# A change to a kernel

A Trainium2 kernel in Tile for eight cores. Each change is traced through the code before it is run; then its result is given, and at the end why.

## The inputs

From the reference program:

~~~python
kernel_name = 'mk_seq_preln_d2_jaxref_r8_64d589'
~~~

The reference program's inputs, by name, type and shape, before any split over the cores:

~~~text
L0_attn_x: bfloat16 [4, 1024, 128]
L0_attn_q_heads: bfloat16 [128, 128]
L0_attn_k_heads: bfloat16 [128, 128]
L0_attn_v_heads: bfloat16 [128, 128]
L0_attn_output_proj: bfloat16 [128, 128]
L0_ffn_Wfc_s: bfloat16 [128, 512]
L0_ffn_bfc_s: bfloat16 [512]
L0_ffn_Wproj_s: bfloat16 [512, 128]
L0_ffn_bproj_s: bfloat16 [128]
L0_ffn_Wr: bfloat16 [128, 8]
L0_ffn_Wfc: bfloat16 [8, 128, 512]
L0_ffn_bfc: bfloat16 [8, 512]
L0_ffn_Wproj: bfloat16 [8, 512, 128]
L0_ffn_bproj: bfloat16 [8, 128]
L1_attn_Wq: bfloat16 [128, 16, 64]
L1_attn_Wkv_down: bfloat16 [128, 32]
L1_attn_Wk_up: bfloat16 [32, 16, 64]
L1_attn_Wv_up: bfloat16 [32, 16, 64]
L1_attn_Wout: bfloat16 [16, 64, 128]
L1_ffn_gate_w: bfloat16 [16, 128]
L1_ffn_expert_bias: bfloat16 [16]
L1_ffn_w_gate: bfloat16 [16, 128, 128]
L1_ffn_w_up: bfloat16 [16, 128, 128]
L1_ffn_w_down: bfloat16 [16, 128, 128]
L1_ffn_shared_gate_w: bfloat16 [128, 128]
L1_ffn_shared_up_w: bfloat16 [128, 128]
L1_ffn_shared_down_w: bfloat16 [128, 128]
~~~

## The kernel

This version passes the check below. Parts that the changes do not touch are left out, as marked.

~~~python
import math
import ml_dtypes
import numpy as np
import concourse.bass as bass
import concourse.tile as tile
from concourse import mybir
from concourse.libnrt import PhysicalAddress
from concourse.replica_groups import get_dma_mask_from_physical, logical_to_physical_core_id
BF = mybir.dt.bfloat16
F32 = mybir.dt.float32
AF = mybir.ActivationFunctionType
OP = mybir.AluOpType
# ... lines 13 to 24 left out
def _consts():
    ident = np.eye(128)
# ... lines 27 to 35 left out
    blob = np.concatenate([ident, e.reshape(128, -1), bsel.reshape(128, -1), row0], 1)
# ... lines 37 to 48 left out
def kernel(tc, ins, outs):
# ... lines 50 to 56 left out
    thr_d = nc.inline_tensor(np.ascontiguousarray(pos.reshape(8, 128, 1)), name="c_thr")
    key_d = nc.inline_tensor(np.ascontiguousarray(pos.reshape(1, 1024)), name="c_key")
    rmh_d = nc.inline_tensor(np.repeat(np.eye(16, dtype=np.float32), 8, 0), name="c_rmh")
    scratch = [nc.dram_tensor(n, sh, dt) for n, sh, dt in (
# ... lines 61 to 65 left out
    with (
        tc.sbuf_pool(name="const", bufs=1) as cp,
        tc.tile_pool(name="pS", bufs=2, space=PSUM) as pS,
        tc.tile_pool(name="pY", bufs=1, space=PSUM) as pY,
        tc.tile_pool(name="pM", bufs=2, space=PSUM) as pM,
        nc.allow_low_precision(reason="bf16 matmul operands"),
    ):
        work_pool = tc.sbuf_pool(name="work", bufs=1)
        wp = work_pool.__enter__()
# ... lines 75 to 84 left out
        ident = cp.tile([128, 128], BF, name="ident")[:]
# ... lines 86 to 94 left out
        nc.scalar.dma_start(out=ident, in_=blob_d[:, 0:128])
# ... lines 96 to 154 left out
        def layernorm(xin, T, xn, tag):
# ... lines 156 to 161 left out
                nc.vector.bn_aggr(out=mv[:, t, :], in_=st[:, t, :])
            nc.vector.tensor_scalar(out=ve[:], in0=mv[:, :, 1], scalar1=1e-5, scalar2=None, op0=OP.add)
            nc.gpsimd.tensor_tensor(out=rs[:], in0=ve[:], in1=mhalf[:, 0:T], op=OP.pow)
            for t in range(T):
                nc.vector.tensor_scalar(out=xn[:, t, :], in0=xin[:, t, :], scalar1=mv[:, t, 0:1],
                                        scalar2=rs[:, t:t + 1], op0=OP.subtract, op1=OP.mult)
        def misc(shape, dt=F32):
            return pM.tile(shape, dt, name="misc", tag="misc")
        wqu = cp.tile([128, 128], BF, name="wqu")
# ... lines 171 to 177 stand in the diff
        qv0 = cp.tile([128, 2, 4, 512], BF, name="qv0")
        def ln0(hf):
            js = slice(4 * hf, 4 * hf + 4)
            T = 4
            xin, xn = xall[:, js, :], xn0[:, js, :]
            st = wp.tile([128, T, 6], F32, name=f"sta{hf}")
            mv = wp.tile([128, T, 2], F32, name=f"mva{hf}")
            ve = wp.tile([128, T], F32, name=f"vea{hf}")
# ... lines 186 to 193 left out
            nc.vector.tensor_scalar(out=ve[:], in0=mv[:, :, 1], scalar1=1e-5, scalar2=None, op0=OP.add)
            nc.gpsimd.tensor_tensor(out=rs[:], in0=ve[:], in1=mhalf[:, 0:T], op=OP.pow)
            yield
            for t in range(T):
                nc.vector.tensor_scalar(out=xn[:, t, :], in0=xin[:, t, :], scalar1=mv[:, t, 0:1],
                                        scalar2=rs[:, t:t + 1], op0=OP.subtract, op1=OP.mult)
            yield
        def p0_t(hf):
            tp = misc([128, 4, 128], BF)
            for j in range(4):
                nc.tensor.transpose(tp[:, j, :], xn0[:, 4 * hf + j, :], ident)
# ... lines 205 to 210 left out
        def p0_q(hf, mm, v, qp=None, cp_=None):
            qp = misc([128, 512])[:] if qp is None else qp
            for k in range(2):
                nc.tensor.matmul(qp[:, 256 * k:256 * k + 256].rearrange("p (j c) -> p j c", j=4), lhsT=wqm[:, v, 2 * mm + k, :],
                                 rhs=xn0T[:, 4 * hf:4 * hf + 4, 0:64], start=(k == 0), stop=(k == 1), skip_group_check=True)
            (cp_ or nc.vector.tensor_copy)(out=qv0[:, v, 2 * mm:2 * mm + 2, 256 * hf:256 * hf + 256],
                                           in_=qp.rearrange("p (k c) -> p k c", k=2))
        def p0_v(hf):
            vp = misc([128, 4, 128])
            for j in range(4):
                nc.tensor.matmul(vp[:, j, :], lhsT=xn0T[:, 4 * hf + j, :], rhs=wkv0[:, 1, :], start=(j == 0), stop=(j == 3),
                                 skip_group_check=True)
            nc.vector.tensor_copy(out=v0[:, 4 * hf:4 * hf + 4, :], in_=vp[:])
        def wom_build():
            wTp = misc([128, 128], BF)
            nc.tensor.transpose(wTp[:], w4[:, 3, :], ident)
            nc.vector.tensor_copy(out=woT[:], in_=wTp[:])
            for m in range(4):
                nc.vector.tensor_scalar(out=wom[:, m, :], in0=woT[:], scalar1=rm[:, m:m + 1], scalar2=None, op0=OP.mult)
        l1 = ln0(1)
        with tc.manual_schedule(engines={mybir.EngineType.PE, mybir.EngineType.DVE}):
# ... lines 232 to 239 left out
            for i in range(2):
                nc.tensor.transpose(wTp[:, i, :], w4[:, i, :], ident)
# ... lines 242 to 253 left out
            p0_k(0, pY.tile([128, 512], F32, name="kp", tag="SS")[:], nc.scalar.copy)
            p0_q(0, 0, 0, pS.tile([128, 512], F32, name="sp", tag="S")[:])
            p0_q(0, 0, 1, pS.tile([128, 512], F32, name="sp", tag="S")[:], nc.scalar.copy)
            wTp = misc([128, 2, 128], BF)
            nc.tensor.transpose(wTp[:, 0, :], w4[:, 2, :], ident)
# ... lines 259 to 262 left out
        x2 = [wp.tile([128, 2, 128], F32, name=f"x2_{q}") for q in range(2)]
        xn1T = [wp.tile([128, 256], BF, name=f"xn1T_{q}") for q in range(2)]
        gate0 = [wp.tile([128, 2, 8], F32, name=f"gate0_{q}") for q in range(2)]
        gT = [wp.tile([128, 2, 128], BF, name=f"gT_{q}") for q in range(2)]
        xn2T = [wp.tile([128, 256], BF, name=f"xn2T_{q}") for q in range(2)]
        qv1 = cp.tile([128, 2, 4, 512], BF, name="qv1")
        Lt = cp.tile([128, 8, 2, 64], BF, name="Lt")
        Ln = cp.tile([128, 8, 32], BF, name="Ln")
        Lt2 = Lt[:].rearrange("p j s c -> p j (s c)")
# ... lines 272 to 282 stand in the diff
        wvo = cp.tile([128, 4, 128], BF, name="wvo")
        wkv4 = cp.tile([128, 4, 32], BF, name="wkv4")
        gwT = cp.tile([128, 16], F32, name="gwT")
        wgT, wuT, wdT = [cp.tile([128, 17, 128], BF, name=f"wT{i}") for i in range(3)]
        def late():
            for q in range(2):
                nc.gpsimd.memset(gpad[q][:], 0.0)
                nc.gpsimd.memset(gpad[q][:, :, 0:1], 1.0)
            nc.vector.tensor_copy(out=identf[:], in_=ident)
# ... lines 292 to 297 left out
        def prep_a():
            nc.vector.tensor_copy(out=wrf[:], in_=wr[:])
            tp = misc([128, 8, 128], BF)
            for a in range(8):
                nc.tensor.transpose(tp[:, a, :], wq1[:, 128 * a:128 * a + 128], ident)
            nc.vector.tensor_copy(out=wqT[:], in_=tp[:])
        def prep_b():
            tp = misc([128, 2, 8, 32], BF)
            for i, w in enumerate((wku, wvu)):
                for a in range(8):
                    nc.tensor.transpose(tp[:, i, a, :], w[:, 128 * a:128 * a + 128], ident[0:32, 0:32])
            nc.vector.tensor_copy(out=wkuT[:], in_=tp[:])
        def prep_c(b):
            f = misc([128, 8, 32])
            for a in range(8):
                nc.tensor.matmul(f[:, a, :], lhsT=wqT[64 * b:64 * b + 64, a, :], rhs=wkuT[64 * b:64 * b + 64, 0, a, :],
                                 start=(a == 0), stop=(a == 7), skip_group_check=True)
            nc.vector.tensor_copy(out=wf1[:, b].rearrange("d (a b) c -> d a b c", b=2)[:, :, b, :], in_=f[:])
        def prep_d(b):
            f = misc([128, 4, 128])
            for a in range(8):
                h = 2 * a + b
                g, r = h // 4, h % 4
                nc.tensor.matmul(f[32 * r:32 * r + 32, g, :], lhsT=wkuT[64 * b:64 * b + 64, 1, a, :], rhs=wou[64 * b:64 * b + 64, a, :],
                                 start=(g == 0), stop=(g == 3), skip_group_check=True, tile_position=(64 * b, 32 * r))
            for r in (b, b + 2):
                nc.vector.tensor_copy(out=wvo[32 * r:32 * r + 32], in_=f[32 * r:32 * r + 32])
        def prep_e():
            nc.vector.tensor_copy(out=wkv4[:], in_=wkv[:].unsqueeze(1).to_broadcast([128, 4, 32]))
            tp = misc([128, 16], BF)
            nc.tensor.transpose(tp[:], gw[:], ident[0:16, 0:16])
            nc.vector.tensor_copy(out=gwT[:], in_=tp[:])
        def prep_f(tl, o, a, n):
            tp = misc([128, 8, 128], BF)
            for k in range(n):
                nc.tensor.transpose(tp[:, k, :], tl[:, a + k, :], ident)
# ... lines 334 to 338 left out
        def norm(st, s, SSr, ysb, yn):
            hi, lo = SSr
            R = misc([128, 2, 256])
            for gl in range(2):
                for k, rr in enumerate((hi, lo)):
                    nc.tensor.matmul(R[:, gl, :], lhsT=BSEL[:, 2 * s + gl, :], rhs=rr[:], start=(gl == 0 and k == 0),
                                     stop=(k == 1), skip_group_check=True)
            nc.vector.tensor_tensor(out=yn[:, 2 * s:2 * s + 2, :], in0=ysb[s][:], in1=R[:], op=OP.mult)
        def oproj(yn, wo, xres, xout):
            op_ = misc([128, 2, 128])
            for t in range(2):
                for g in range(4):
                    nc.tensor.matmul(op_[:, t, :], lhsT=yn[:, g, t:256:2], rhs=wo[:, g, :], start=(t == 0 and g == 0),
                                     stop=(g == 3), skip_group_check=True)
            nc.vector.tensor_tensor(out=xout[:], in0=op_[:], in1=xres, op=OP.add)
        def rec_of(SS, qt):
            src = SS
            if qt == 0:
                src = wp.tile([128, 256], F32, name="ssb", tag="ssb", bufs=2)
                nc.vector.tensor_copy(out=src[:], in_=SS[:])
            rec = wp.tile([128, 256], F32, name="rec", tag="rec", bufs=2)
            nc.vector.reciprocal(out=rec[:], in_=src[:])
            hi = wp.tile([128, 256], BF, name="rhi", tag="rhi", bufs=2)
            nc.vector.tensor_copy(out=hi[:], in_=rec[:])
            lo = wp.tile([128, 256], BF, name="rlo", tag="rlo", bufs=2)
            nc.vector.tensor_tensor(out=lo[:], in0=rec[:], in1=hi[:], op=OP.subtract)
            return hi, lo
        def post(L, qt, SSr, ysb):
# ... lines 367 to 375 left out
            def c3():
# ... lines 377 to 381 left out
                else:
                    (nc.scalar.copy if qt else nc.vector.tensor_copy)(out=xn3T[qt][:].rearrange("d (t p) -> d t p", t=2), in_=tp[:])
                st["xf"] = wp.tile([128, 2, 128], F32, name="xf", tag="xf", bufs=2)
                nc.vector.tensor_copy(out=st["xf"][:], in_=tp[:])
            def c4():
                ne = (8, 16)[L]
                lp = misc([128, 2, ne])
                for t in range(2):
                    nc.tensor.matmul(lp[:, t, :], lhsT=st["xf"][:, t, :], rhs=(wrf, gwT)[L][:], start=(t == 0), stop=(t == 1),
                                     skip_group_check=True)
                (router0, router1)[L](qt, lp)
            def c5():
                if L == 0:
                    tp = misc([128, 2, 128], BF)
                    for t in range(2):
                        nc.tensor.transpose(tp[:, t, :], gpad[qt][:, t, :], ident)
                    nc.vector.tensor_copy(out=gT[qt][:], in_=tp[:])
                else:
                    tp = misc([16, 2, 128], BF)
                    for t in range(2):
                        nc.tensor.transpose(tp[:, t, :], gp1[qt][:, t, :], ident)
                    nc.vector.tensor_copy(out=gT1[qt][:].rearrange("e (t p) -> e t p", t=2), in_=tp[:])
            return [c0, c1, c2, c3, c4, c5]
        def router0(qt, lp):
            lg = wp.tile([128, 2, 8], F32, name="lg", tag="lg", bufs=2)
            nc.vector.tensor_copy(out=lg[:], in_=lp[:])
            m8 = wp.tile([128, 2, 8], F32, name="m8", tag="m8", bufs=2)
            for t in range(2):
                nc.vector.max(out=m8[:, t, :], in_=lg[:, t, :])
            df = wp.tile([128, 2, 4], F32, name="df", tag="df", bufs=2)
            nc.vector.tensor_tensor(out=df[:, :, 0:1], in0=m8[:, :, 0:1], in1=m8[:, :, 1:2], op=OP.subtract)
            nc.scalar.activation(df[:, :, 1:2], df[:, :, 0:1], AF.Tanh, scale=0.5)
            nc.vector.tensor_scalar(out=df[:, :, 2:3], in0=df[:, :, 1:2], scalar1=-0.5, scalar2=0.5, op0=OP.mult, op1=OP.add)
            ga = wp.tile([128, 2, 8], F32, name="ga", tag="ga", bufs=4)
            for t in range(2):
                nc.vector.tensor_scalar(out=ga[:, t, :], in0=lg[:, t, :], scalar1=m8[:, t, 0:1], scalar2=df[:, t, 1:2],
                                        op0=OP.is_ge, op1=OP.mult)
            gb = wp.tile([128, 2, 8], F32, name="gb", tag="gb", bufs=4)
            for t in range(2):
                nc.vector.tensor_scalar(out=gb[:, t, :], in0=lg[:, t, :], scalar1=m8[:, t, 1:2], scalar2=df[:, t, 2:3],
                                        op0=OP.is_ge, op1=OP.mult)
            nc.vector.tensor_tensor(out=gate0[qt][:], in0=ga[:], in1=gb[:], op=OP.add)
            nc.vector.tensor_copy(out=gpad[qt][:, :, 1:9], in_=gate0[qt][:])
        def router1(qt, lp):
            sc = wp.tile([128, 4, 2, 16], F32, name="sc", tag="sc", bufs=2)
            nc.scalar.activation(sc[:, 0], lp[:], AF.Tanh, scale=0.5)
            nc.vector.tensor_scalar(out=sc[:, 1], in0=sc[:, 0], scalar1=0.5, scalar2=0.5, op0=OP.mult, op1=OP.add)
            nc.vector.tensor_tensor(out=sc[:, 2], in0=sc[:, 1], in1=ebias[:].unsqueeze(1).to_broadcast([128, 2, 16]), op=OP.add)
            m8 = wp.tile([128, 2, 12], F32, name="m81", tag="m81", bufs=2)
            for t in range(2):
                nc.vector.max(out=m8[:, t, 0:8], in_=sc[:, 2, t, :])
                nc.vector.scalar_tensor_tensor(out=sc[:, 3, t, :], in0=sc[:, 2, t, :], scalar=m8[:, t, 7:8], in1=sc[:, 1, t, :],
# ... lines 434 to 441 stand in the diff
        def at(n, fn):
            bg.setdefault(n, []).append(fn)
        def attn_items(L, kT, qv, vsl, scale):
            state = {}
            ysbs = {}
            for qt in range(2):
                nb = len(UNITS[qt])
                for s in range(2):
                    for bi, units in enumerate(UNITS[qt]):
                        stp = {}
                        for p in range(2):
                            def pre(qt=qt, s=s, units=units, p=p):
                                S = pS.tile([128, 2, 512], F32, name="S", tag="S")
                                off = 0
                                for (j, qo, n) in units:
                                    for rl in range(2):
                                        nc.tensor.matmul(
# ... lines 459 to 461 left out
                                            start=True, stop=(j < 4 * qt), skip_group_check=True)
                                    if j >= 4 * qt:
                                        for rl in range(2):
                                            hs = slice(64 * rl, 64 * rl + 64)
                                            nc.tensor.matmul(
                                                S[:, rl, off:off + 2 * n].rearrange("a (g n) -> a g n", g=2)[:, :, 0:64],
                                                lhsT=mneg[hs, :], rhs=ident[hs, hs].unsqueeze(1).to_broadcast([64, 2, 64]),
                                                start=False, stop=True, skip_group_check=True)
                                    off += 2 * n
                                return S
                            def act(S, qt=qt, units=units, p=p, stp=stp):
                                tot = sum(2 * n for _, _, n in units)
                                P = wp.tile([128, 2, 512], BF, name="P", tag="P", bufs=6)
                                nc.scalar.activation(P[:, :, 0:tot], S[:, :, 0:tot], AF.Exp, scale=scale)
                                stp[p] = P
                            def pst(qt=qt, s=s, units=units, bi=bi, nb=nb, stp=stp, n=len(items) + 0):
                                if bi == 0:
                                    state["Y"] = pY.tile([128, 2, 256], F32, name="Y", tag="Y")
                                    if s == 0:
                                        state["SS"] = pY.tile([128, 256], F32, name="SS", tag="SS")
                                Y, SS = state["Y"], state["SS"]
                                off = 0
                                for ui, (j, qo, n_) in enumerate(units):
                                    first = bi == 0
                                    last = bi == nb - 1 and ui == len(units) - 1
                                    for r in range(4):
                                        nc.tensor.matmul(
                                            Y[32 * r:32 * r + 32, :, qo:qo + n_], lhsT=vsl(j, r),
                                            rhs=stp[r % 2][:, r // 2, off:off + 2 * n_].rearrange("a (g n) -> a g n", g=2),
                                            start=first, stop=last, skip_group_check=True, tile_position=(0, 32 * r))
                                    for gl in range(2):
                                        for r in range(4):
                                            rt = (r + 2) % 4
                                            nc.tensor.matmul(
                                                SS[32 * rt:32 * rt + 32, qo:qo + n_], lhsT=E[:, 2 * s + gl, :],
                                                rhs=stp[r % 2][:, r // 2, off + gl * n_:off + gl * n_ + n_],
                                                start=first and s == 0 and gl == 0, stop=last and s == 1 and gl == 1,
                                                skip_group_check=True, tile_position=(0, 32 * rt))
                                    off += 2 * n_
                                if bi == nb - 1:
                                    y = wp.tile([128, 2, 256], F32, name="ysb", tag="ysb", bufs=4)
                                    (nc.scalar.copy if qt * s else nc.vector.tensor_copy)(out=y[:], in_=Y[:])
                                    ysbs[qt, s] = y
                                    if s == 1:
                                        SSr = rec_of(SS, qt)
                                        cl = post(L, qt, SSr, [ysbs[qt, 0], ysbs[qt, 1]])
                                        offs = ((5, 7, 9, 13, 15, 21) if L == 0 else (4, 6, 7, 11, 13, 16)) if qt == 0 else ((3, 4, 5, 7, 9, 13) if L == 0 else (3, 4, 5, 7, 8, 10))
                                        for o_, c in zip(offs, cl):
                                            at(cur[0] + o_, c)
                            items.append((pre, act, pst if p == 1 else None))
        cur = [0]
        def ffn0_items():
            for qt in range(2):
                stt = {}
                order = [1, 2, 3, 4, 5, 6, 7, 8, 0]
                for k, e in enumerate(order):
                    hold = {}
                    def pre(qt=qt, e=e):
                        F = pS.tile([128, 4, 256], F32, name="F", tag="S")
                        for hc in range(4):
                            nc.tensor.matmul(F[:, hc, :], lhsT=wfc[:, e, hc:512:4], rhs=xn1T[qt][:], start=(hc % 2 == 0),
                                             stop=True, skip_group_check=True)
                        return F
                    def act(F, hold=hold):
                        h = wp.tile([128, 4, 256], BF, name="h", tag="h", bufs=3)
                        nc.scalar.activation(h[:], F[:], AF.Gelu_apprx_tanh)
                        hold["h"] = h
                    def pst(qt=qt, e=e, k=k, hold=hold, stt=stt):
                        h = hold["h"]
                        if k % 2 == 0:
                            tg = ("Y", "SS")[(k // 2) % 2]
                            stt["o"] = pY.tile([128, 2, 2, 128], F32, name="o" + tg, tag=tg)
                        o = stt["o"]
                        for t in range(2):
                            for hc in range(4):
                                nc.tensor.matmul(o[:, t, k % 2, :], lhsT=h[:, hc, 128 * t:128 * t + 128], rhs=wpj[:, e, hc, :],
                                                 start=(k % 2 == 0 and t == 0 and hc == 0), stop=(hc == 3 and e > 0),
                                                 skip_group_check=True)
                            if e == 0:
                                nc.tensor.matmul(o[:, t, k % 2, :], lhsT=gT[qt][:, t, :], rhs=bpj[:], start=False, stop=True,
                                                 skip_group_check=True)
                        if k % 2 == 1:
                            for t in range(2):
                                for kk in range(2):
                                    ee = e - 1 + kk
                                    nc.vector.scalar_tensor_tensor(
                                        out=x2[qt][:, t, :], in0=o[:, t, kk, :], scalar=gate0[qt][:, t, ee - 1:ee],
                                        in1=(x1 if ee == 1 else x2)[qt][:, t, :], op0=OP.mult, op1=OP.add)
                        if e == 0:
                            nc.vector.tensor_tensor(out=x2[qt][:], in0=o[:, :, 0, :], in1=x2[qt][:], op=OP.add)
                            xn = ln_chain(x2[qt], f"c{qt}", BF)
                            offs = (3, 4, 5, 6, 7) if qt == 0 else (3, 5, 7, 7, 9)
                            for o_, c in zip(offs, (lambda: mid_a(qt, xn), lambda: mid_b(qt), lambda: mid_q(qt, 0),
                                                    lambda: mid_q(qt, 1), lambda: keys1(xo1[qt], 1, qt))):
                                at(cur[0] + o_, c)
                    items.append((pre, act, pst))
        def mid_a(qt, xn):
            tp = misc([128, 2, 128], BF)
            for t in range(2):
                nc.tensor.transpose(tp[:, t, :], xn[:, t, :], ident)
            (nc.vector.tensor_copy if qt else nc.scalar.copy)(out=xn2T[qt][:].rearrange("d (p t) -> d t p", t=2), in_=tp[:])
# ... lines 563 to 565 left out
        def mid_q(qt, gg):
            for v in range(2):
                qp = misc([128, 2, 256])
                for k in range(2):
                    g = 2 * gg + k
                    nc.tensor.matmul(qp[:, k, :], lhsT=wf1[:, v, 4 * g:4 * g + 4, :].rearrange("d r c -> d (r c)"), rhs=xn2T[qt][:],
                                     start=(k == 0), stop=(k == 1), skip_group_check=True)
                dst = qv1[:, v, 2 * gg:2 * gg + 2, 256 * qt:256 * qt + 256]
                if qt == 0 and v == 0:
                    nc.scalar.copy(out=dst, in_=qp[:])
                else:
                    nc.vector.tensor_copy(out=dst, in_=qp[:])
        def keys1(src, side, qt):
            m_ = misc([128, 512])
            lp, np_ = m_[:, 0:256], m_[:, 256:384].rearrange("p (j c) -> p j c", j=4)
            hs = slice(64 * side, 64 * side + 64)
            nc.tensor.matmul(lp, lhsT=wkv4[:].rearrange("d r c -> d (r c)"), rhs=src[:], start=True, stop=True, skip_group_check=True)
            for j in range(4):
                nc.tensor.matmul(np_[hs, j, :], lhsT=src[:, 64 * j:64 * j + 64], rhs=wkv[:],
                                 start=False, stop=(j == 3), skip_group_check=True, tile_position=(0, 64 * side))
            cp_ = nc.scalar.copy if qt == 0 else nc.vector.tensor_copy
            cp_(out=Lt[:, 4 * qt:4 * qt + 4, side, :], in_=lp.rearrange("p (j c) -> p j c", c=64))
# ... lines 588 to 611 stand in the diff
                n //= 2
                nc.vector.tensor_tensor(out=a[:, 0:n], in0=a[:, 0:n], in1=a[:, n:2 * n], op=OP.max)
            nc.vector.tensor_reduce(out=dst, in_=a[:, 0:n], axis=mybir.AxisListType.X, op=OP.max)
        def sqchunk(m):
            if m == 0:
# ... lines 617 to 624 stand in the diff
        def sq_q0():
            qp = misc([128, 512])
            for hf in range(2):
                nc.tensor.matmul(qp[:, 256 * hf:256 * hf + 256].rearrange("p (j c) -> p j c", j=4), lhsT=wqu[:],
                                 rhs=xn0T[:, 4 * hf:4 * hf + 4, 0:64], start=(hf == 0), stop=True, skip_group_check=True)
            nc.scalar.square(out=sqq[:], in_=qp[:])
        def blockmax(k, rhs, dst):
            bp = misc([128, 512])
            nc.tensor.matmul(bp[:], lhsT=b832[:, 128 * k:128 * k + 128], rhs=rhs, start=True, stop=True)
            nc.vector.tensor_reduce(out=dst, in_=bp[:], axis=AXX, op=OP.max)
        def squares(src, tag):
# ... lines 636 to 642 stand in the diff
        held = {}
        def st_a():
            held["k"] = squares(kT0[:].rearrange("p a b -> p (a b)"), "k")
        def st_b():
            blockmax(0, sqq[:], fl[:, 0:1])
            blockmax(0, held["k"][:, 0:512], tmx[:, 0:1])
        def st_c():
            blockmax(0, held["k"][:, 512:1024], tmx[:, 1:2])
            join(0, 1)
# ... lines 652 to 660 left out
        def verdict():
# ... lines 662 to 666 left out
            nc.vector.tensor_tensor(out=bs[:, 0, :], in0=recvf[:, :, 0], in1=recvf[:, :, 1], op=OP.mult)
            nc.vector.tensor_tensor(out=bs[:, 1, :], in0=bp[:], in1=recvf[:, :, 3], op=OP.mult)
# ... lines 669 to 674 left out
            nc.vector.tensor_reduce(out=cs[:], in_=cp_[:], axis=mybir.AxisListType.X, op=OP.add)
# ... lines 676 to 693 left out
        def ffn1_items():
            for qt in range(2):
                stt = {}
                for k in range(9):
                    def pre(qt=qt, es=ES[k]):
                        G = pS.tile([128, 2, 2, 256], F32, name="G", tag="S")
                        for i, w in enumerate((wgT, wuT)[0:1 + qt]):
                            for ei, e in enumerate(es):
                                nc.tensor.matmul(G[:, i, ei, :], lhsT=w[:, e, :], rhs=xn3T[qt][:], start=(ei == 0), stop=True,
                                                 skip_group_check=True)
                        return G
                    def act(G, qt=qt, k=k, es=ES[k], stt=stt):
                        ne = len(es)
                        sg = wp.tile([128, 2, 256], BF, name="sg", tag="sg", bufs=4)
                        nc.scalar.activation(sg[:, 0:ne, :], G[:, 0, 0:ne, :], AF.Silu)
                        hh = wp.tile([128, 2, 256], BF, name="hh", tag="hh", bufs=4)
                        if qt == 0:
                            nc.vector.tensor_tensor(out=hh[:, 0:ne, :], in0=u0[:, es[0]:es[-1] + 1, :], in1=sg[:, 0:ne, :], op=OP.mult)
# ... lines 712 to 730 stand in the diff
                        nc.vector.tensor_tensor(out=yb[qt][:].rearrange("p (t d) -> p t d", t=2), in0=stt["acc"][:],
# ... lines 732 to 740 stand in the diff
        nc.gpsimd.memset(ones1[:], 1.0)
        nc.gpsimd.memset(recvf[:], 0.0)
        with tc.collective(replica_groups=groups, shared_outs=[xo1[0][:], xo1[1][:], recv[:], recvf[:]], sems=5) as cc:
            def send_pair(qt):
                for arm in tc.SwitchCoreId([POOL], n=256):
                    me = arm.logical
                    ph = logical_to_physical_core_id(me ^ 1, arm.node_id_4)
                    pa = PhysicalAddress.from_phys(ph, node_id=arm.node_id_4)
# ... lines 749 to 778 left out
            attn_items(1, Lt2, qv1, lambda j, r: Ln[:, j, :], 0.125)
            ffn1_items()
            NA = 40
            at(0, lambda: p0_v(0))
            at(2, lambda: (p0_q(0, 1, 0), p0_q(0, 1, 1)))
            at(0, lambda: next(l1))
            at(0, late)
            at(2, lambda: p0_t(1))
            at(4, lambda: p0_k(1))
            at(6, lambda: (p0_q(1, 0, 0), p0_q(1, 0, 1)))
            at(8, lambda: p0_v(1))
            at(8, wom_build)
            at(10, lambda: (p0_q(1, 1, 0), p0_q(1, 1, 1)))
            fill += [prep_a, prep_b, lambda: prep_c(0), lambda: prep_c(1), lambda: prep_d(0), lambda: prep_d(1), prep_e]
# ... lines 793 to 799 stand in the diff
            at(95, send_flags)
            at(108, verdict)
            with tc.manual_schedule(engines={mybir.EngineType.PE}):
                tiles = {0: items[0][0](), 1: items[1][0]()}
                N = len(items)
                for n in range(N):
                    cur[0] = n
                    pre, act, pst = items[n]
                    act(tiles.pop(n))
                    if n + 2 < N:
                        tiles[n + 2] = items[n + 2][0]()
                    if pst:
# ... lines 812 to 819 stand in the diff
                        elif 58 + 10 <= n < 98 and fill2:
                            work += [fill2.pop(0) for _ in range(min(1, len(fill2)))]
                    with tc.high_priority(offset=PRI):
                        for fn in hot:
                            fn()
                    for fn in work:
                        fn()
                    if n == NA + 17:
                        assert not fill
                while lagq:
                    cur[0] += 1
                    lagq.pop(0)()
                while bg:
                    for fn in bg.pop(min(bg)):
                        fn()
# ... lines 835 to 837 left out
        with tc.If(okv < 2048):
            _safe_path(tc, ins, out, dict(
                wkv0=wkv0, wqu=wqu, woT=woT, wfc=wfc, wpj=wpj, bpj=bpj, wrf=wrf, gwT=gwT, wf1=wf1, wkv=wkv, wvo=wvo, wgT=wgT, wuT=wuT,
                wdT=wdT, ident=ident, identf=identf, ebias=ebias, mhalf=mhalf), scratch, (thr_d, key_d, rmh_d), pS, pM, cp)
def _safe_path(tc, ins, out, W, scratch, consts, pS, pM, cp):
# ... lines 843 to 845 left out
    ident, identf = W["ident"], W["identf"]
    AX = mybir.AxisListType.X
    x = ins["L0_attn_x"]
    with tc.sbuf_pool(name="fbc", bufs=1) as fc, tc.sbuf_pool(name="fb", bufs=1) as fp:
        def misc(shape, dt=F32):
            return pM.tile(shape, dt, name="misc", tag="misc")
# ... lines 852 to 858 left out
        def ln(xin, dt):
# ... lines 860 to 865 left out
            nc.vector.tensor_scalar(out=rs[:], in0=mv[:, 1:2], scalar1=1e-5, scalar2=None, op0=OP.add)
            nc.gpsimd.tensor_tensor(out=rs[:], in0=rs[:], in1=W["mhalf"][:, 0:1], op=OP.pow)
            nc.vector.tensor_scalar(out=xn[:], in0=xin, scalar1=mv[:, 0:1], scalar2=rs[:], op0=OP.subtract, op1=OP.mult)
            return xn
        def tr(xn, dst, f32=False):
            tp = misc([128, 128], F32 if f32 else BF)
            nc.tensor.transpose(tp[:], xn, identf[:] if f32 else ident)
            nc.vector.tensor_copy(out=dst, in_=tp[:])
            return tp
        def attn(scores, vrhs, w, scale, mk, y):
            for h in range(16):
                S = pS.tile([128, 2, 512], F32, name="fS", tag="S")
                scores(h, S)
                sb = sb_
                nc.vector.tensor_tensor(out=sb[:], in0=S[:].rearrange("p a b -> p (a b)"), in1=mk[:], op=OP.add)
# ... lines 881 to 884 left out
                nc.scalar.activation(P[:].rearrange("p a b -> p (a b)"), sb[:], AF.Exp, scale=scale, accum_out=m[:, 1:2])
                nc.vector.reciprocal(out=m[:, 2:3], in_=m[:, 1:2])
                tp = misc([128, 8, 128], BF)
                for j in range(8):
                    nc.tensor.transpose(tp[:, j, :], P[:, j, :], ident)
# ... lines 890 to 894 left out
                nc.vector.tensor_scalar(out=y[:, h * w:h * w + w], in0=o[:], scalar1=m[:, 2:3], scalar2=None, op0=OP.mult)
        def causal(i):
# ... lines 897 to 899 left out
            nc.vector.tensor_scalar(out=mk[:], in0=keyi[:], scalar1=th[:], scalar2=-1e30, op0=OP.is_gt, op1=OP.mult)
            return mk
        def loads(pairs):
            for dst, src in pairs:
                nc.sync.dma_start(out=dst, in_=src)
# ... lines 905 to 921 left out
        with tc.For_i(0, 4, 1) as b:
# ... lines 923 to 925 left out
            with tc.For_i(0, 8, 1) as i:
# ... lines 927 to 935 left out
                def sc0(h, S):
                    qh = fp.tile([128, 128], BF, name="fqh")
                    nc.vector.tensor_scalar(out=qh[:], in0=qT[:], scalar1=rmh[:, h:h + 1], scalar2=None, op0=OP.mult)
# ... lines 939 to 947 left out
                nc.vector.tensor_tensor(out=x1[:], in0=op_[:], in1=xt[:], op=OP.add)
# ... lines 949 to 957 left out
                m8 = fp.tile([128, 8], F32, name="fm8")
                nc.vector.max(out=m8[:], in_=lg[:])
                df = fp.tile([128, 4], F32, name="fdf")
                nc.vector.tensor_tensor(out=df[:, 0:1], in0=m8[:, 0:1], in1=m8[:, 1:2], op=OP.subtract)
                nc.scalar.activation(df[:, 1:2], df[:, 0:1], AF.Tanh, scale=0.5)
                nc.vector.tensor_scalar(out=df[:, 2:3], in0=df[:, 1:2], scalar1=-0.5, scalar2=0.5, op0=OP.mult, op1=OP.add)
                ga = fp.tile([128, 8], F32, name="fga")
                nc.vector.tensor_scalar(out=ga[:], in0=lg[:], scalar1=m8[:, 0:1], scalar2=df[:, 1:2], op0=OP.is_ge, op1=OP.mult)
                gb = fp.tile([128, 8], F32, name="fgb")
                nc.vector.tensor_scalar(out=gb[:], in0=lg[:], scalar1=m8[:, 1:2], scalar2=df[:, 2:3], op0=OP.is_ge, op1=OP.mult)
                gt = fp.tile([128, 8], F32, name="fgt")
                nc.vector.tensor_tensor(out=gt[:], in0=ga[:], in1=gb[:], op=OP.add)
# ... lines 970 to 976 left out
                for e in (1, 2, 3, 4, 5, 6, 7, 8, 0):
                    F = pS.tile([128, 4, 128], F32, name="fF", tag="S")
                    for hc in range(4):
                        nc.tensor.matmul(F[:, hc, :], lhsT=W["wfc"][:, e, hc:512:4], rhs=xb[:], start=(hc == 0), stop=True,
                                         skip_group_check=True)
# ... lines 982 to 986 left out
                    if e:
                        nc.vector.scalar_tensor_tensor(out=x2[:], in0=o[:], scalar=gt[:, e - 1:e], in1=(x1 if e == 1 else x2)[:],
                                                       op0=OP.mult, op1=OP.add)
                    else:
                        nc.tensor.matmul(o[:], lhsT=gT[:], rhs=W["bpj"][:], start=False, stop=True)
                        nc.vector.tensor_tensor(out=x2[:], in0=o[:], in1=x2[:], op=OP.add)
# ... lines 993 to 1004 left out
        with tc.For_i(0, 4, 1) as b:
# ... lines 1006 to 1008 left out
            with tc.For_i(0, 8, 1) as i:
# ... lines 1010 to 1029 left out
                nc.vector.tensor_tensor(out=x3[:], in0=op_[:], in1=x2[:], op=OP.add)
# ... lines 1031 to 1036 left out
                sc = fp.tile([128, 4, 16], F32, name="hsc")
                nc.scalar.activation(sc[:, 0], lp[:], AF.Tanh, scale=0.5)
                nc.vector.tensor_scalar(out=sc[:, 1], in0=sc[:, 0], scalar1=0.5, scalar2=0.5, op0=OP.mult, op1=OP.add)
                nc.vector.tensor_tensor(out=sc[:, 2], in0=sc[:, 1], in1=W["ebias"][:], op=OP.add)
                m8 = fp.tile([128, 10], F32, name="hm8")
                nc.vector.max(out=m8[:, 0:8], in_=sc[:, 2])
                nc.vector.scalar_tensor_tensor(out=sc[:, 3], in0=sc[:, 2], scalar=m8[:, 7:8], in1=sc[:, 1], op0=OP.is_ge, op1=OP.mult,
                                               accum_out=m8[:, 8:9])
                nc.vector.reciprocal(out=m8[:, 9:10], in_=m8[:, 8:9])
                gt = fp.tile([128, 16], F32, name="hgt")
                nc.vector.tensor_scalar(out=gt[:], in0=sc[:, 3], scalar1=m8[:, 9:10], scalar2=2.826, op0=OP.mult, op1=OP.mult)
                ya = fp.tile([128, 128], F32, name="hya")
                yo = fp.tile([128, 128], BF, name="hyo")
                for e in range(17):
                    G = pS.tile([128, 2, 128], F32, name="fG", tag="S")
                    for k, wt in enumerate((W["wgT"], W["wuT"])):
                        nc.tensor.matmul(G[:, k, :], lhsT=wt[:, e, :], rhs=xb[:], start=(k == 0), stop=True, skip_group_check=True)
                    sg = fp.tile([128, 128], BF, name="hsg")
                    nc.scalar.activation(sg[:], G[:, 0, :], AF.Silu)
                    hh = fp.tile([128, 128], BF, name="hhh")
                    nc.vector.tensor_tensor(out=hh[:], in0=G[:, 1, :], in1=sg[:], op=OP.mult)
                    o = misc([128, 128])
                    nc.tensor.matmul(o[:], lhsT=hh[:], rhs=W["wdT"][:, e, :], start=True, stop=True)
                    if e == 0:
                        nc.vector.tensor_tensor(out=ya[:], in0=o[:], in1=x3[:], op=OP.add)
                    else:
                        nc.vector.scalar_tensor_tensor(out=(yo if e == 16 else ya)[:], in0=o[:], scalar=gt[:, e - 1:e], in1=ya[:],
                                                       op0=OP.mult, op1=OP.add)
                loads([(out[bass.ds(b, 1)][0].rearrange("(j p) d -> j p d", p=128)[bass.ds(i, 1)][0], yo[:])])
~~~

## The check

Each version is built for the chip and then run in the instruction-level simulator with its race detector on. The run must end, and the outputs must be finite and agree with the reference within bounds. A version can fail by a data race, a semaphore race, a deadlock, NaN or inf, wrong values, a read of memory that it has not written, or a refusal by the build. The simulator fills memory that was never written with NaN and refuses most reads of bytes that still belong to an earlier tile. Tile gives a tile its slot at its first write; tiles of one tag take their slots in the order in which the code first writes them, while other ready work may be reordered; a deadlock over slots is found when the kernel is built. The race detector takes semaphore waits and drains, with what follows from them, as order. Queue order serves between TensorE's matmuls and transposes, except in the row-tile case below; on another engine it does not order a compute instruction's write after an earlier compute instruction's read, whatever the distance. It also counts as data races, when nothing orders them, two engines on one PSUM bank and 32-partition quadrant, reads included; two matmuls from different row tiles of one tiling mode into one bank and quadrant; and two Pool instructions in which different Q7 cores both read or both write the same 16 partitions, the cores being counted from each operand's start partition. A wait on an engine's compute instruction covers its earlier compute instructions. Most reads of SBUF or PSUM bytes last written under another tensor's name are refused, padding included.

## Change 1, to the kernel above

~~~diff
--- before.py
+++ after.py
@@ -171,7 +171,7 @@
         wkv0 = cp.tile([128, 2, 128], BF, name="wkv0")
         wom = cp.tile([128, 4, 128], BF, name="wom")
         woT = cp.tile([128, 128], BF, name="woT")
-        xn0 = wp.tile([128, 8, 128], BF, name="xn0")
+        xn0 = wp.tile([128, 8, 128], BF, name="xn0", tag="sqk")
         xn0T = cp.tile([128, 8, 128], BF, name="xn0T")
         kT0 = cp.tile([128, 8, 128], BF, name="kT0")
         v0 = cp.tile([128, 8, 128], BF, name="v0")
@@ -272,11 +272,12 @@
         yn1 = [wp.tile([128, 4, 256], BF, name=f"yn1_{q}") for q in range(2)]
         x3 = [wp.tile([128, 2, 128], F32, name=f"x3_{q}") for q in range(2)]
         xn3T = [wp.tile([128, 256], BF, name=f"xn3T_{q}") for q in range(2)]
+        gate1 = [wp.tile([128, 2, 16], F32, name=f"gate1_{q}") for q in range(2)]
         gp1 = [wp.tile([128, 2, 16], BF, name=f"gp1_{q}") for q in range(2)]
         gT1 = [wp.tile([16, 256], BF, name=f"gT1_{q}") for q in range(2)]
         yb = [wp.tile([128, 256], BF, name=f"yb_{q}") for q in range(2)]
         wrf = cp.tile([128, 8], F32, name="wrf")
-        wqT = wp.tile([128, 8, 128], BF, name="wqT")
+        wqT = wp.tile([128, 8, 128], BF, name="wqT", tag="sql")
         wkuT = wp.tile([128, 2, 8, 32], BF, name="wkuT")
         wf1 = cp.tile([128, 2, 16, 32], BF, name="wf1")
         nc.gpsimd.memset(wf1[:], 0.0)
@@ -434,8 +435,9 @@
                                                op0=OP.is_ge, op1=OP.mult, accum_out=m8[:, t, 8:9])
             nc.vector.reciprocal(out=m8[:, :, 9:10], in_=m8[:, :, 8:9])
             for t in range(2):
-                nc.vector.tensor_scalar(out=gp1[qt][:, t, :], in0=sc[:, 3, t, :], scalar1=m8[:, t, 9:10], scalar2=2.826,
+                nc.vector.tensor_scalar(out=gate1[qt][:, t, :], in0=sc[:, 3, t, :], scalar1=m8[:, t, 9:10], scalar2=2.826,
                                         op0=OP.mult, op1=OP.mult)
+            nc.vector.tensor_copy(out=gp1[qt][:], in_=gate1[qt][:])
         bg = {}
         fill = []
         items = []
@@ -588,24 +590,24 @@
             cp_(out=Ln[hs, 4 * qt:4 * qt + 4, :], in_=np_[hs])
         u0 = cp.tile([128, 17, 256], BF, name="u0", tag="w127")
         ES = [[0]] + [[2 * k - 1, 2 * k] for k in range(1, 9)]
-        def gates(qt, es):
+        gbs = [wp.tile([128, 16, 256], BF, name="gbs", tag="gbs")] * 2
+        def gates(qt, k):
+            es = ES[k]
             gb = misc([128, 2, 256])
             for ei, e in enumerate(es):
                 nc.tensor.matmul(gb[:, ei, :], lhsT=ident[0:16, e - 1:e].to_broadcast([16, 128]), rhs=gT1[qt][:], start=(ei == 0),
                                  stop=True, skip_group_check=True)
-            return gb
+            (nc.scalar.copy if qt else nc.vector.tensor_copy)(out=gbs[qt][:, es[0] - 1:es[-1], :], in_=gb[:])
         def up0(k):
             es = ES[k]
             U = misc([128, 2, 256])
             for ei, e in enumerate(es):
                 nc.tensor.matmul(U[:, ei, :], lhsT=wuT[:, e, :], rhs=xn3T[0][:], start=(ei == 0), stop=True, skip_group_check=True)
-            if k == 0:
-                nc.vector.tensor_copy(out=u0[:, 0:1, :], in_=U[:, 0:1, :])
+            if k in GATED0:
+                nc.vector.tensor_tensor(out=u0[:, es[0]:es[-1] + 1, :], in0=U[:], in1=gbs[0][:, es[0] - 1:es[-1], :], op=OP.mult)
             else:
-                gb = gates(0, es)
-                g0 = wp.tile([128, 2, 256], BF, name="g0", tag="ug", bufs=2)
-                nc.vector.tensor_copy(out=g0[:], in_=gb[:])
-                nc.vector.tensor_tensor(out=u0[:, es[0]:es[-1] + 1, :], in0=U[:], in1=g0[:], op=OP.mult)
+                nc.vector.tensor_copy(out=u0[:, es[0]:es[-1] + 1, :], in_=U[:, 0:len(es), :])
+        GATED0 = (1, 2, 3, 4)
         lagq = []
         def maxtree(a, n, dst):
             while n > 128:
@@ -617,8 +619,8 @@
                 held["a"] = wp.tile([128, 2048], BF, name="am", tag="am")
             a = held["a"]
             c = slice(512 * m, 512 * m + 512)
-            nc.gpsimd.tensor_tensor(out=a[:, c], in0=qv1[:, 0, m, :], in1=qv1[:, 1, m, :], op=OP.add)
-            nc.gpsimd.tensor_tensor(out=a[:, c], in0=a[:, c], in1=a[:, c], op=OP.mult)
+            nc.vector.tensor_tensor(out=a[:, c], in0=qv1[:, 0, m, :], in1=qv1[:, 1, m, :], op=OP.add)
+            nc.vector.tensor_tensor(out=a[:, c], in0=a[:, c], in1=a[:, c], op=OP.mult)
         sqq = wp.tile([128, 512], BF, name="sqq")
         tmx = wp.tile([128, 4], F32, name="tmx")
         AXX = mybir.AxisListType.X
@@ -636,7 +638,7 @@
             b = wp.tile([128, 1024], BF, name="sq" + tag, tag="sq" + tag)
             for k in range(2):
                 c = slice(512 * k, 512 * k + 512)
-                nc.gpsimd.tensor_tensor(out=b[:, c], in0=src[:, c], in1=src[:, c], op=OP.mult)
+                nc.vector.tensor_tensor(out=b[:, c], in0=src[:, c], in1=src[:, c], op=OP.mult)
             return b
         def join(k, col):
             nc.vector.tensor_tensor(out=fl[:, col:col + 1], in0=tmx[:, 2 * k:2 * k + 1], in1=tmx[:, 2 * k + 1:2 * k + 2], op=OP.max)
@@ -712,19 +714,34 @@
                         elif k == 0:
                             nc.vector.tensor_tensor(out=hh[:, 0:1, :], in0=G[:, 1, 0:1, :], in1=sg[:, 0:1, :], op=OP.mult)
                         else:
-                            gb = gates(1, es)
-                            sgg = wp.tile([128, 2, 256], BF, name="sgg", tag="ug", bufs=2)
-                            nc.vector.tensor_tensor(out=sgg[:], in0=gb[:], in1=sg[:], op=OP.mult)
-                            nc.vector.tensor_tensor(out=hh[:], in0=G[:, 1], in1=sgg[:], op=OP.mult)
+                            ug = wp.tile([128, 2, 256], BF, name="ug", tag="ug", bufs=3)
+                            nc.vector.tensor_tensor(out=ug[:], in0=G[:, 1], in1=gbs[1][:, es[0] - 1:es[-1], :], op=OP.mult)
+                            nc.vector.tensor_tensor(out=hh[:], in0=ug[:], in1=sg[:], op=OP.mult)
                         lagq.append(lambda: down(qt, k, es, hh, stt))
                     def down(qt, k, es, hh, stt):
                         if k == 0:
                             tg = ("Y", "SS")[qt]
                             stt["acc"] = pY.tile([128, 2, 128], F32, name="o" + tg, tag=tg)
+                        plain = qt == 0 and k > 0 and k not in GATED0
+                        o = misc([128, 2, 2, 128]) if plain else None
                         for t in range(2):
                             for ei, e in enumerate(es):
-                                nc.tensor.matmul(stt["acc"][:, t, :], lhsT=hh[:, ei, 128 * t:128 * t + 128], rhs=wdT[:, e, :],
-                                                 start=(k == 0 and t == 0), stop=(k == 8), skip_group_check=True)
+                                nc.tensor.matmul(o[:, t, ei, :] if plain else stt["acc"][:, t, :], lhsT=hh[:, ei, 128 * t:128 * t + 128],
+                                                 rhs=wdT[:, e, :], start=(t == 0 and ei == 0 if plain else k == 0 and t == 0),
+                                                 stop=(k == 8 or plain), skip_group_check=True)
+                        if plain:
+                            gy = wp.tile([128, 2, 2, 128], BF, name="gy", tag="gy", bufs=4)
+                            for t in range(2):
+                                for ei, e in enumerate(es):
+                                    nc.scalar.activation(gy[:, t, ei, :], o[:, t, ei, :], AF.Copy, scale=gate1[qt][:, t, e - 1:e])
+                            lagq.append(lambda: acc_gy(qt, k, gy, stt))
+                        elif k == 8:
+                            fin(qt, stt)
+                    def acc_gy(qt, k, gy, stt):
+                        for t in range(2):
+                            for kk in range(2):
+                                nc.tensor.matmul(stt["acc"][:, t, :], lhsT=ident, rhs=gy[:, t, kk, :], start=False, stop=(k == 8),
+                                                 skip_group_check=True)
                         if k == 8:
                             fin(qt, stt)
                     def fin(qt, stt):
@@ -732,9 +749,15 @@
                                                 in1=x3[qt][:], op=OP.add)
                         nc.scalar.copy(out=recv[:, qt, 0, :, 0, :], in_=yb[qt][:].rearrange("p (t d) -> p t d", t=2))
                         send_out(qt)
-                    def pst(first=(qt == 0 and k == 0)):
+                    def pst(first=(qt == 0 and k == 0), qt=qt, k=k):
                         if not first:
-                            lagq.pop(0)()
+                            todo = lagq[:-1]
+                            del lagq[:-1]
+                            for fn in todo:
+                                fn()
+                        if qt == 1 and k + 2 <= 8:
+                            for kk in ((1, 2) if k == 0 else (k + 2,)):
+                                gates(1, kk)
                     items.append((pre, act, pst))
         groups = [list(range(8))]
         ones1 = cp.tile([128, 1], BF, name="ones1")
@@ -793,7 +816,7 @@
             fT = lambda tl, o: [lambda a=a: prep_f(tl, o, a, min(8, 17 - a)) for a in range(0, 17, 8)]
             fill += fT(wun, wuT) + fT(wgn, wgT)
             fill2 = fT(wdn, wdT)
-            UPS = [84, 86, 88, 90, 92, 94, 95, 96, 97]
+            UPS = {81: [0], 83: [5], 85: [6], 86: [-1], 87: [7], 88: [-2], 89: [8], 90: [1], 91: [-3], 92: [2], 93: [-4], 94: [3], 96: [4]}
             cold = {28: [st_a], 66: [sq_q0], 74: [st_b], 76: [st_c, st_d], 88: [st_e], 90: [st_f]}
             for m in range(4):
                 cold.setdefault(68 + 2 * m, []).append(lambda m=m: sqchunk(m))
@@ -812,8 +835,8 @@
                         pst()
                     hot = bg.pop(n, [])
                     work = cold.pop(n, [])
-                    if n in UPS:
-                        work.append(lambda k=UPS.index(n): up0(k))
+                    for kk in UPS.get(n, ()):
+                        work.append(lambda kk=kk: up0(kk) if kk >= 0 else gates(0, -kk))
                     if n % 2 == 0 and not hot:
                         if 12 <= n < NA:
                             work += [fill.pop(0) for _ in range(min(1 if n < 26 else 2, len(fill)))]
~~~

### Trace

**Step 1. The hunks in order.**
- `xn0` takes tag `sqk`, shared with the `squares(..., "k")` buffer. Both are [128, 1024] bf16, 2 KiB per partition.
- New `gate1[q]`, F32 [128,2,16]. `wqT` takes tag `sql`, 2 KiB.
- `router1` writes `gate1`, then copies it to `gp1`.
- `gbs` is one tile of 16×256 bf16 (8 KiB), listed twice. `gates(qt, k)` now evacuates into it. `up0` multiplies by it for k in 1..4 and copies plainly otherwise.
- `sqchunk` and `squares` move from Pool to DVE.
- `ffn1_items`: `act` for qt 1 reads `gbs[1]`; `down` has a `plain` path through a `misc` bank, `gy` and `acc_gy`.
- `pst` drains `lagq[:-1]` and, for qt 1, issues `gates(1, kk)`.
- `UPS` becomes a dict; negative entries mean `gates(0, -kk)`.

**Step 2. Shared tags `sqk` and `sql`.** Could a square take the slot while `xn0` is still needed? The last printed reader of `xn0` is `p0_t(1)`, queued by `at(2, lambda: p0_t(1))`. The square is first written in `st_a`, at 28. `wqT` is read by `prep_c`, which belongs to `fill`, and `assert not fill` stands at n = 57. The squares that remain are queued at 74 and later. Each old tile's accessors come earlier in code order than the next first write, so the slot can be released.

**Step 3. `gate1` and `gp1`.** The loop writes both t of `gate1[qt]` in F32, and the copy reads it whole. Its other reader is `scale=gate1[qt][:, t, e - 1:e]`, a [128,1] operand on ScalarE, which that engine takes. For `plain` blocks k = 5..8, e runs 9..16 and columns 8..15, inside 16.

**Step 4. Squares on DVE.** The operands are SBUF bf16 and both inputs start at partition 0, so the different-quadrant hang of the Vector engine cannot arise here. Tile supplies the waits.

**Step 5. Item numbering.** `attn_items` gives `4 * (nb0 + nb1)` items. `UNITS` is left out, but `NA = 40` and the bound `58 + 10 <= n < 98` fix the layout: layer 0 attention 0..39, ffn0 40..57, layer 1 attention 58..97, ffn1 98..115. Item 98 is (qt 0, k 0), 106 is (0, 8), 107 is (1, 0), and 108 is (1, 1). With causal units of 256, 192, 128 and 64 queries packed into 512 columns, nb would be 3 and 7, which agrees with 40.

**Step 6. `gates(0, k)` against `gT1[0]`.** Layer 1, qt 0 occupies 58..69, and its last `pst` is at 69. `offs` is (4, 6, 7, 11, 13, 16), so c3 runs at 80, c4 at 82 and c5 at 85. c5 writes `gT1[0]`. `UPS` puts `up0(0)` at 81, after c3 wrote `xn3T[0]`, and `gates(0, 1)` at 86, after c5. `gates(0, 2)` is at 88, `gates(0, 3)` at 91, `gates(0, 4)` at 93. Their readers `up0(1)` to `up0(4)` come at 90, 92, 94 and 96. Every write of `gbs` rows 0..7 precedes its read.

**Step 7. `lagq` by hand.** At 98 the queue is [d0] and nothing runs. At 99 it is [d0, d1], and d0 runs. At 104 (k = 6) `del lagq[:-1]` leaves [d6], then d5 runs and appends a5: [d6, a5]. At 105 d6 and a5 run. At 107 it is [d8, a7, d0'], and d8 and a7 run, leaving [d0', a8]. At 108 d0' and a8 run, so `fin(0)` comes after every accumulation. The final `while lagq` drains the rest. The order is sound.

**Step 8. PSUM of the plain path.** `o` is 2×2×128 fp32, 2 KiB, one bank. Only t = 0, ei = 0 has `start`. It clears the bits, and the other three regions find them clear and overwrite, as the Trainium skill's page on PSUM states for disjoint columns. `acc_gy` adds with `start=False` to columns that d0 has already set. This closes.

**Step 9. `gates(1, kk)` against `gT1[1]`.** Does c5 of qt 1 come before the first of these calls? The last layer 1 attention item is 97, with p = 1, so its `pst` runs there with `cur[0] = 97`. For qt 1 and L = 1, `offs` is `(3, 4, 5, 7, 8, 10)`: c3 at 104, c4 at 105, c5 at 107. c5 holds the only printed write, `nc.vector.tensor_copy(out=gT1[qt][:]...`.

Now the trip n = 107, item (qt 1, k 0). The loop body runs `act(tiles.pop(n))`, the pre of 109, then `pst()`, and only afterwards `hot = bg.pop(n, [])` and `for fn in hot: fn()`. Inside that `pst`, `if qt == 1 and k + 2 <= 8` holds with k = 0, and `for kk in ((1, 2) if k == 0 else ...)` calls `gates(1, 1)` and `gates(1, 2)`. Each issues a matmul with `rhs=gT1[qt][:]`, qt = 1. c5 is still waiting in `bg[107]`.

So four matmuls read `gT1[1]` before any instruction in code order has written it.

**Step 10. Can anything rescue that order?** `high_priority` around `hot` changes priority, but dependencies follow the traced order: the read is traced first, so c5's write becomes a write after it rather than its source. PE is also under `manual_schedule`, so these matmuls stand before c5's transposes on the queue. `gT1` has one tile per q, so writing `gT1[0]` at 85 does not fill `gT1[1]`. Before the change the first `gates(1, ...)` call sat in `act` of k = 1, at n = 108, one trip after c5; the move to `pst` of k = 0 costs exactly that trip. Lines 292 to 297 and some others are left out; no printed line writes `gT1[1]` earlier.

**Step 11. The remaining places.** `gates(1, 3)` at 108 and later come after c5. `gbs` is one tile for both q, but the last reader of qt 0 is `up0(4)` at 96, and the first qt 1 write is at 107. In `act` for qt 1, `G[:, 1]` is the only PSUM input of its `tensor_tensor`. The SBUF total cannot be formed from the printed lines.

**Step 12. Weighing.** One fault stands, and it does not depend on the schedule: at n = 107 `gates(1, 1)` and `gates(1, 2)` use `gT1[1]`, whose first write comes later in the same trip. Such a tile has no slot or data when it is read, so a refusal of an unwritten read is the expected first failure. Less likely forms are NaN carried onward, or a scheduler deadlock over the slot.

Verdict before the run: it reads memory that it has not written, or goes out of bounds (chance of passing: 6 in 100).

### Result

The version read memory that it had not written, or went out of bounds.

~~~text
concourse.bass_interp.WorkerFailure: Worker process crashed during simulation: 2 (exit code 1), 3 (exit code 1), 4 (exit code 1), 5 (exit code 1), 6 (exit code 1), 7 (exit code 1), 8 (exit code 1)
Worker 2 raised RuntimeError: Attempt to read data for sbuf tensor gT1_1_313 (id: 85) accessed memory that's uninitialized
(The other workers' errors are in this exception's `raised`, and on stderr.)
~~~

## Trying a fix

Step 9 already found this: `gT1_1_313` is its `gT1[1]`, read in the `pst` of 107 before c5 writes it. `act` of 108 needs `gates(1, 1)`, so the reads cannot move later; c5 must come one trip earlier, at 106, still after c4 at 105.

~~~diff
--- before.py
+++ after.py
@@ -508,5 +508,5 @@
                                         SSr = rec_of(SS, qt)
                                         cl = post(L, qt, SSr, [ysbs[qt, 0], ysbs[qt, 1]])
-                                        offs = ((5, 7, 9, 13, 15, 21) if L == 0 else (4, 6, 7, 11, 13, 16)) if qt == 0 else ((3, 4, 5, 7, 9, 13) if L == 0 else (3, 4, 5, 7, 8, 10))
+                                        offs = ((5, 7, 9, 13, 15, 21) if L == 0 else (4, 6, 7, 11, 13, 16)) if qt == 0 else ((3, 4, 5, 7, 9, 13) if L == 0 else (3, 4, 5, 7, 8, 9))
                                         for o_, c in zip(offs, cl):
                                             at(cur[0] + o_, c)
~~~

With offset 9, c5 is traced at 97 + 9 = 106, after `router1` at 105 has written `gp1[1]` and before the first `gates(1, ...)` at 107. The later gates keep their order. The `misc` users only change places, each with an evacuation that needs nothing later on TensorE. What remains is a fault the crash hid: the SBUF sharing, the plain path's values, or `send_out(0)` in the left-out lines. These look less likely than a pass. Chance of passing: 85 in 100.

The patched version passed the check.

The run confirms that c5 at 106 closes the refused read; the patched version was not run on a chip. The patch cures the fault and keeps all of change 1. It gives up one trip of distance between c4 at 105 and c5. "so the reads cannot move later" is false: the printed loop leaves room between `for fn in hot:` of 107 and `act` of 108.

## Why change 1 failed

The rule comes from the check: most reads of memory that the version has not written are refused, the matmul's read of `gT1[1]` here included. A read can only take its data dependency from a write traced earlier.

In the kernel before the change, `gb = gates(1, es)` stood in `act` of k = 1, one trip after c5. A chip would be harmed: the code would multiply by stale bytes in the gates of experts 1 to 4 for qt 1 (not run).

The trace in hindsight. Step 9 decided it, by comparing the trip of c5 with the order of `pst()` and `hot` inside the driver loop. Step 10 rightly closed the rescue by `high_priority` and manual scheduling.

Step 5 inferred the counts 3 and 7, since `UNITS` is left out; they fit `NA = 40`. Step 2 rested partly on unprinted users of `sql`, and step 10 on lines 292 to 297. The result settles that nothing earlier wrote `gT1[1]`. The patched version, which differs only in the `offs` line, bears out the closings of steps 2, 4, 7 and 8 in the simulator; it settles nothing about a chip.

To carry over. When a call that reads a tile moves to an earlier pipeline slot, compute the trip of its writer and, if both fall in the same trip, check which of them the driver loop runs first.
